# A change to a kernel

A Trainium2 kernel in raw Bass for eight cores. Each change is traced through the code before it is run; then its result is given, and at the end why.

## The inputs

From the reference program:

~~~python
kernel_name = 'mk_prb_d1_jaxref_2048_d7b596'
def setup_inputs(seed: int = 0):
    np.random.seed(seed)
    _w = jnp.asarray
    def _L0_attn_setup():
        import jax, jax.numpy as jnp
        import numpy as np
        B, S, D = (2, 2048, 2048)
        N_HEADS, N_KV_HEADS = (16, 4)
        HEAD_DIM = D // N_HEADS
        def _apply_rope(xh, positions):
            Dh = xh.shape[-1]
            half = Dh // 2
            freqs = 1.0 / 10000.0 ** (jnp.arange(half, dtype=jnp.float32) / half)
            angles = positions[:, None].astype(jnp.float32) * freqs[None, :]
            cos, sin = (jnp.cos(angles), jnp.sin(angles))
            xp = xh.reshape(*xh.shape[:-1], half, 2)
            x0, x1 = (xp[..., 0], xp[..., 1])
            r0 = x0 * cos - x1 * sin
            r1 = x0 * sin + x1 * cos
            return jnp.stack([r0, r1], axis=-1).reshape(xh.shape)
        key = jax.random.key(seed)
        ks = jax.random.split(key, 5)
        x = jax.random.normal(ks[0], (B, S, D), dtype=jnp.float32)
        W_q = jax.random.normal(ks[1], (D, D), dtype=jnp.float32) * 0.02
        W_k = jax.random.normal(ks[2], (D, N_KV_HEADS * HEAD_DIM), dtype=jnp.float32) * 0.02
        W_v = jax.random.normal(ks[3], (D, N_KV_HEADS * HEAD_DIM), dtype=jnp.float32) * 0.02
        W_o = jax.random.normal(ks[4], (D, D), dtype=jnp.float32) * 0.02
        return {'x': x, 'W_q': W_q, 'W_k': W_k, 'W_v': W_v, 'W_o': W_o}
    _L0_attn_in = _L0_attn_setup()
    def _L0_ffn_setup():
        import jax, jax.numpy as jnp
        import numpy as np
        HIDDEN = 2048
        INTER = 8192
        B, S = (4, 1024)
        def _qmatmul(x, w_int8, scale):
            y = jnp.einsum('bsh,ho->bso', x, w_int8.astype(x.dtype))
            return y * scale
        key = jax.random.key(seed)
        ks = jax.random.split(key, 7)
        x = jax.random.normal(ks[0], (B, S, HIDDEN), dtype=jnp.float32)
        w_gate = jax.random.randint(ks[1], (HIDDEN, INTER), -128, 128, dtype=jnp.int32).astype(jnp.int8)
        w_up = jax.random.randint(ks[2], (HIDDEN, INTER), -128, 128, dtype=jnp.int32).astype(jnp.int8)
        w_down = jax.random.randint(ks[3], (INTER, HIDDEN), -128, 128, dtype=jnp.int32).astype(jnp.int8)
        s_gate = jax.random.uniform(ks[4], (INTER,), dtype=jnp.float32) * 0.02 + 0.001
        s_up = jax.random.uniform(ks[5], (INTER,), dtype=jnp.float32) * 0.02 + 0.001
        s_down = jax.random.uniform(ks[6], (HIDDEN,), dtype=jnp.float32) * 0.02 + 0.001
        return {'x': x, 'w_gate': w_gate, 'w_up': w_up, 'w_down': w_down, 's_gate': s_gate, 's_up': s_up, 's_down': s_down}
    _L0_ffn_in = _L0_ffn_setup()
    _d = {
        "L0_attn_x": _L0_attn_in["x"],
        "L0_attn_W_q": _L0_attn_in["W_q"],
        "L0_attn_W_k": _L0_attn_in["W_k"],
        "L0_attn_W_v": _L0_attn_in["W_v"],
        "L0_attn_W_o": _L0_attn_in["W_o"],
        "L0_ffn_w_gate": _L0_ffn_in["w_gate"],
        "L0_ffn_w_up": _L0_ffn_in["w_up"],
        "L0_ffn_w_down": _L0_ffn_in["w_down"],
        "L0_ffn_s_gate": _L0_ffn_in["s_gate"],
        "L0_ffn_s_up": _L0_ffn_in["s_up"],
        "L0_ffn_s_down": _L0_ffn_in["s_down"],
    }
    _x0 = _d["L0_attn_x"]
    _d["L0_attn_x"] = jax.random.normal(jax.random.fold_in(jax.random.key(seed), 1), (8, 2048, 2048), dtype=_x0.dtype)
    del _x0
    return _d
~~~

## The kernel

This version passes the check below. Parts that the changes do not touch are left out, as marked.

~~~python
import contextlib
import math
import numpy as np
import concourse.bass as bass
import concourse.mybir as mybir
from concourse.bass_utils import run_bass_kernel_spmd
F32 = mybir.dt.float32
BF16 = mybir.dt.bfloat16
I8 = mybir.dt.int8
AF = mybir.ActivationFunctionType
ALU = mybir.AluOpType
AX = mybir.AxisListType
S = 2048
D = 2048
H = 16
G = 4
DC = 16
HB = 8
NT = 4
TS = 512
# ... lines 21 to 31 stand in the diff
        self.h = h
        self.n = 0
def build_program():
    nc = bass.Bass("TRN2", target_bir_lowering=False)
    dt = nc.dram_tensor
    x_nat = dt("x_nat", [S, D], F32, kind="ExternalInput").ap()
    xTd = dt("xT", [D, S], F32, kind="ExternalInput").ap()
    wqd = dt("wq", [H, 128, DC, 128], F32, kind="ExternalInput").ap()
# ... lines 40 to 48 stand in the diff
    cosd = dt("cosT", [128, S], F32, kind="ExternalInput").ap()
    sind = dt("sinT", [128, S], F32, kind="ExternalInput").ap()
    idd = dt("ident", [128, 128], F32, kind="ExternalInput").ap()
    outd = dt("outT", [D, S], F32, kind="ExternalOutput").ap()
    xscr = dt("xn_scr", [2, 128, DC, TS], BF16).ap()
    qscr = dt("q_scr", [H, NT, 128, TS], BF16).ap()
# ... lines 55 to 61 stand in the diff
        for tok in tokens:
            if tok is None:
                continue
            sem, val = tok
            if val > 0 and waited[eng].get(id(sem), 0) < val:
                waited[eng][id(sem)] = val
                streams[eng].append(lambda e, h=sem.h, v=val: e.wait_ge(h, v))
    stack = contextlib.ExitStack()
    with stack:
        mksem = lambda name: Sem(stack.enter_context(nc.semaphore(name)))
        done_by = {"t": mksem("s_t"), "v": mksem("s_v"), "s": mksem("s_s"), "g": mksem("s_g")}
        def op(eng, build):
            sem = done_by[eng]
            sem.n += 1
            streams[eng].append(lambda e, b=build, h=sem.h: b(e).then_inc(h, 1))
            return (sem, sem.n)
        def dma(eng, lane, build):
            lane.n += 16
            streams[eng].append(lambda e, b=build, h=lane.h: b(e).then_inc(h, 16))
            return (lane, lane.n)
        def mm(out, lhsT, rhs, start, stop):
            streams["t"].append(lambda t, o=out, l=lhsT, r=rhs, a=start, z=stop: t.matmul(
                o, l, r, start=a, stop=z, skip_group_check=True))
        def mm_last(out, lhsT, rhs, start, stop):
            return op("t", lambda t, o=out, l=lhsT, r=rhs, a=start, z=stop: t.matmul(
                o, l, r, start=a, stop=z, skip_group_check=True))
        top = [nc.sbuf_base + 31 & ~31]
        def place(name, shape, dtype, offset=None):
            size = 4 if dtype == F32 else 2
            for n in shape[1:]:
                size *= n
            if offset is None:
                offset = top[0]
                top[0] += size + 31 & ~31
            return nc.alloc_sbuf_tensor_at(name, shape, dtype, offset=offset)
# ... lines 97 to 100 left out
        KB = 1024
        ones = place("ones", [128, 128], BF16)
        sgh = place("sgh", [128, IC], F32)
        sgu = place("sgu", [128, IC], F32)
        sd_sb = place("sd_sb", [128, DC], F32)
        isq_sb = place("isq_sb", [128, 1], F32)
# ... lines 107 to 114 stand in the diff
        a_sm = region(14 * KB)
        a_ring = region(28 * KB)
        assert top[0] <= nc.sbuf_usable_end, (top[0], nc.sbuf_usable_end)
        ring = [place("ring%d" % i, [128, DC, 128], BF16, a_ring + 4 * KB * i) for i in range(RING)]
        wab = [place("wab%d" % i, [128, 7, HB, 128], BF16, a_ring + 14 * KB * i) for i in range(2)]
# ... lines 120 to 143 left out
        qmaxs = small("qmaxs", [128, G, H // G, NT])
        st6 = [small("st6_%d" % i, [128, 4, 6]) for i in range(2)]
        mv = [small("mv%d" % i, [128, 2, 2]) for i in range(2)]
# ... lines 147 to 176 stand in the diff
        l_wv = mksem("l_wv")
        l_cs = lanes("cs", NT)
        l_kst = lanes("kst", 2)
        l_vst = lanes("vst", 2)
        l_spill = lanes("spill", 2)
        l_xop = mksem("l_xop")
# ... lines 183 to 193 stand in the diff
                self.loaded, self.used = [], []
            def request(self, n):
                while len(self.loaded) <= min(n, len(self.sources) - 1):
                    k = len(self.loaded)
                    i = (self.first + k) % RING
                    wait("g", *([self.used[k - RING]] if k >= RING else self.gates[i]))
                    self.loaded.append(dma("g", l_ring[i], lambda g, d=ring[i], s=self.sources[k]: g.dma_start(
                        d[:], s)))
            def take(self, n):
                wait("t", self.loaded[n])
                return ring[(self.first + n) % RING]
            def release(self, n, done):
# ... lines 206 to 242 stand in the diff
        id_loaded = dma("g", l_id, lambda g: g.dma_start(ident[:], idd))
        wait("s", consts)
# ... lines 245 to 258 left out
        proj = Blocks([wkd[g] for g in range(G)] + [wqd[h] for h in range(H)], 1, [[]] * RING)
# ... lines 260 to 299 left out
        def ln_transpose(i, halves):
            t, sub = i // 4, i % 4
            wait("t", rows_ready[i])
            for half in range(2):
# ... lines 304 to 311 left out
                dst = xn[t][:, half * 8:half * 8 + 8, sub * 128:sub * 128 + 128]
# ... lines 313 to 322 left out
        spilled = [None, None]
        m_free = [None]
        av_free = [None]
        s_free = [None, None]
        with contextlib.ExitStack() as pro:
# ... lines 328 to 337 left out
            def norms(left):
                while len(behind) > left:
                    squared, k, dst = behind.pop(0)
                    wait("t", squared, m_free[0])
                    summed = mm_last(ps_m[:], ones[:], sqb[k][:], True, True)
                    sq_free[k] = summed
                    wait("v", summed)
                    m_free[0] = op("v", lambda v, d=dst: v.reduce_max(d, ps_m[:], axis=AX.X))
            def rotated(n, t, dst, biggest, between=()):
# ... lines 347 to 363 left out
                wait("s", freed, sq_free[r])
# ... lines 365 to 367 left out
                wait("g", freed, st_free[r])
# ... lines 369 to 372 left out
            def v_rows(t, sub, between=()):
                vb, tc = sub % 2, 4 * t + sub
                wait("t", wv_loaded, s_free[vb])
# ... lines 376 to 384 left out
                wait("y", s_free[vb])
# ... lines 386 to 413 left out
            stage = lambda t, j: (lambda: ln_stage(t, j))
# ... lines 415 to 433 left out
            for dst, src in ((sg_sb, sgd), (su_sb, sud), (sd_sb, sdd)):
                scales = dma("y", l_const, lambda y, d=dst, s=src: y.dma_start(d[:], s))
            groups = [(keys, 1, k) for k in range(4)] + [(v_rows, t, k) for t in (0, 1) for k in range(4)]
            groups += [(what, t, k) for t in (2, 3) for what in (keys, v_rows) for k in range(4)]
            for n, (what, t, k) in enumerate(groups):
# ... lines 439 to 442 left out
                if n == 11:
                    wait("g", x_loaded[15])
                    proj.request(RING - 1)
            wait("v", scales)
            op("v", lambda v: v.tensor_scalar_mul(sgh[:], sg_sb[:], 0.5))
# ... lines 448 to 457 stand in the diff
                    (XP7, xn[0], HB, xn[1], HB, ALU.add)]
            for h in range(H):
# ... lines 460 to 465 left out
                if h % 2 and sums:
                    slot, one, d1, two, d2, how = sums.pop(0)
                    xop_ready.append(op("v", lambda v, s=slot, a=one, i=d1, b=two, k=d2, f=how: v.tensor_tensor(
# ... lines 469 to 485 stand in the diff
                norms(0)
                wait("v", m_free[0])
                kmax_ready = op("v", lambda v: v.reduce_max(kmax[:], kmaxs[:], axis=AX.X))
                wait("v", kmax_ready)
                for g in range(G):
                    bias_ready = op("v", lambda v, g=g: v.tensor_scalar(
                        bias[:, g], qmaxs[:, g], kmax[:, g:g + 1], NEG_CBOUND, ALU.add, ALU.mult))
                wait("s", bias_ready)
# ... lines 494 to 513 stand in the diff
                done = mm_last(ps_f[bank][:], w[:, slot, HB - 1, :], X[:, x, HB - 1, :], False, stop)
                due, later[:] = later[:], []
                for f in due:
                    f()
                return done
            def on_u(build):
# ... lines 520 to 528 stand in the diff
                        th[k][:], src[:], AF.Tanh, scale=sgh[:, ic:ic + 1]))
                    def close():
                        wait("v", ready, tanh)
                        th_ready[k] = op("v", lambda v: v.scalar_tensor_tensor(
# ... lines 533 to 560 stand in the diff
                def freed(tok):
# ... lines 562 to 629 stand in the diff
        ao_free = [None, None]
        hl_free = [None]
        acc_free = [None, None]
        exp_used = [[], [], [], []]
        def attention(p):
            kv_ready = [None] * G
            qr_ready = [None, None]
            def load_kv(g):
                b = g % 2
                wait("y", *kv_free[b])
# ... lines 640 to 650 left out
            def weigh():
# ... lines 652 to 655 left out
                if i == 0:
                    wait("t", av_free[0])
# ... lines 658 to 672 left out
            def total(c):
                wait("t", c["parts"], m_free[0])
# ... lines 675 to 677 left out
            def invert(c, half):
                wait("v", hl_free[0])
                cols = slice(half * 256, half * 256 + 256)
                c["inverse"] = op("v", lambda v: v.reciprocal(ps_m[:, cols], ps_m[:, cols]))
            def normalise(c):
# ... lines 683 to 687 left out
                ao_free[j % 2] = dma("y", l_ao[j % 2], lambda y: y.dma_start(ascr[t, :, h, :], ao[j % 2][:]))
            ending = {2: split, 4: total, 5: lambda c: invert(c, 1), 6: normalise}
# ... lines 690 to 696 stand in the diff
                    wait("t", qr_ready[j % 2], kv_ready[g])
                    mm(ps_s[:, 0, :], kr[b][:, 256 * i:256 * i + 128], q[:], True, True)
                    done = mm_last(ps_s[:, 1, :], kr[b][:, 256 * i + 128:256 * i + 256], q[:], True, True)
                    wait("s", done, *exp_used[k])
# ... lines 701 to 712 left out
                    else:
                        eng = "v" if i < 4 else "g"
                        wait(eng, e, *((first_e, acc_free[j % 2]) if i == 1 else (summed,)))
                        one = expT[:, (k + 3) % 4, :] if i == 1 else acc[:]
                        summed = op(eng, lambda x, d=acc, o=one, kk=k: x.tensor_add(d[:], o, expT[:, kk, :]))
# ... lines 718 to 720 left out
                    if i == 7:
                        wait("g", summed)
                        summed = op("g", lambda x, d=acc: x.tensor_add(d[:, 0:TS], d[:, 0:TS], d[:, TS:]))
# ... lines 724 to 732 left out
                    yield
            closing = dict(pending, av=evacuate(weigh()))
            yield
# ... lines 736 to 889 stand in the diff
            @block_.tensor
            def _(t):
# ... lines 892 to 894 left out
            def _(v):
# ... lines 896 to 898 left out
            def _(s):
# ... lines 900 to 902 left out
            def _(g):
# ... lines 904 to 906 left out
            def _(y):
# ... lines 908 to 910 left out
def _host_layouts(W_q, W_k, W_v, W_o, wg, wu, wd, s_gate, s_up, s_down):
# ... lines 912 to 915 left out
    m["wq"] = np.ascontiguousarray(
        W_q[:, perm_q].reshape(DC, 128, H, 128).transpose(2, 1, 0, 3))
    m["wk"] = np.ascontiguousarray(
        W_k[:, perm_k].reshape(DC, 128, G, 128).transpose(2, 1, 0, 3))
# ... lines 920 to 932 stand in the diff
    idx = np.arange(64, dtype=np.float64)
    freqs = 1.0 / 10000.0 ** (idx / 64.0)
    ang = freqs[:, None] * np.arange(S, dtype=np.float64)[None, :]
# ... lines 936 to 961 left out
~~~

## The check

Each version is built for the chip and then run in the instruction-level simulator with its race detector on. The run must end, and the outputs must be finite and agree with the reference within bounds. A version can fail by a data race, a semaphore race, a deadlock, NaN or inf, wrong values, a read of memory that it has not written, or a refusal by the build. The simulator fills memory that was never written with NaN and refuses most reads of bytes that still belong to an earlier tile.

## Change 1, to the kernel above

~~~diff
--- before.py
+++ after.py
@@ -21,11 +21,14 @@
 IC = 64
 NP = 2
 RING = 7
+CH = 4
+UNITS = 96
 LEAD = 56
+TAIL = 112
 STEPS = 261
 NEG_CBOUND = -1.02 / (2.0 * math.sqrt(128.0))
 INV_SQRT_HD = 1.0 / math.sqrt(128.0)
-W11, W22, WS5, WS2, WS6, WS7, WS1 = range(7)
+W11, W22, WS2, WS5, WS6, WS7, WS1 = range(7)
 X11, X22, XP1, XM3, XM4, XP6, XP7 = range(7)
 class Sem:
     def __init__(self, h):
@@ -40,9 +43,9 @@
     wkd = dt("wk", [G, 128, DC, 128], F32, kind="ExternalInput").ap()
     wvd = dt("wv", [128, DC, 512], F32, kind="ExternalInput").ap()
     wod = dt("wo", [DC, 128, DC, 128], F32, kind="ExternalInput").ap()
-    wgd = dt("wg8", [IC // 2, 128, 4, HB, 128], I8, kind="ExternalInput").ap()
-    wud = dt("wu8", [IC // 2, 128, 4, HB, 128], I8, kind="ExternalInput").ap()
-    wdd = dt("wd8", [DC, 4, 128, DC, 128], I8, kind="ExternalInput").ap()
+    wgd = dt("wg8", [IC // 2, 128, 6, HB, 128], I8, kind="ExternalInput").ap()
+    wud = dt("wu8", [IC // 2, 128, 6, HB, 128], I8, kind="ExternalInput").ap()
+    wdd = dt("wd8", [CH * HB, 128, 6, HB, 128], I8, kind="ExternalInput").ap()
     sgd = dt("sg", [128, IC], F32, kind="ExternalInput").ap()
     sud = dt("su", [128, IC], F32, kind="ExternalInput").ap()
     sdd = dt("sd", [128, DC], F32, kind="ExternalInput").ap()
@@ -55,7 +58,6 @@
     kscr = dt("k_scr", [G, 128, S], BF16).ap()
     vscr = dt("v_scr", [128, G, DC, 128], BF16).ap()
     ascr = dt("a_scr", [NT, 128, H, TS], BF16).ap()
-    fscr = dt("f_scr", [NP, 128, IC, TS], BF16).ap()
     streams = {"t": [], "v": [], "s": [], "g": [], "y": []}
     waited = {k: {} for k in streams}
     def wait(eng, *tokens):
@@ -107,8 +109,7 @@
         kmaxs = place("kmaxs", [128, G, NT], F32)
         kmax = place("kmax", [128, G], F32)
         bias = place("bias", [128, G, H // G, NT], F32)
-        qr = [place("qr%d" % i, [128, TS], BF16) for i in range(2)]
-        fst = [place("fst%d" % i, [128, TS], BF16) for i in range(2)]
+        ost_2 = place("ost2", [128, 2, TS], F32)
         a_r = [region(64 * KB), region(64 * KB)]
         a_kv = region(16 * KB)
         a_et = region(16 * KB)
@@ -147,30 +148,29 @@
         std = [small("std%d" % i, [128, 2]) for i in range(2)]
         rstd = [small("rstd%d" % i, [128, 2]) for i in range(2)]
         nmr = [small("nmr%d" % i, [128, 2]) for i in range(2)]
-        xop = [place("xop%d" % p, [128, 7, HB, TS], BF16, a_r[p]) for p in range(NP)]
-        m2c = [place("m2c%d" % p, [128, TS], F32, a_r[p] + 56 * KB) for p in range(NP)]
-        usum = [place("usum%d" % p, [128, TS], F32, a_r[p] + 58 * KB) for p in range(NP)]
-        fuse_a = [place("fuse_a%d" % p, [128, IC, TS], BF16, a_r[1 - p]) for p in range(NP)]
+        xop = place("xop", [128, 7, HB, TS], BF16, a_r[0])
+        m2c = place("m2c", [128, TS], F32, a_r[0] + 56 * KB)
+        usum = place("usum", [128, TS], F32, a_r[0] + 58 * KB)
+        qr = [place("qr%d" % i, [128, TS], BF16, a_r[0] + 60 * KB + KB * i) for i in range(2)]
+        fop = place("fop", [128, 7, HB, TS], BF16, a_r[1])
+        ost = [place("ost%d" % i, [128, 2, TS], F32, a_r[1] + 56 * KB + 4 * KB * i) for i in range(2)] + [ost_2]
         kr = [place("kr%d" % i, [128, S], BF16, a_kv + 4 * KB * i) for i in range(2)]
         vt = [place("vt%d" % i, [128, DC, 128], BF16, a_kv + 8 * KB + 4 * KB * i) for i in range(2)]
         expT = place("expT", [128, 4, 2 * TS], BF16, a_et)
         th = [place("th%d" % i, [128, TS], F32, a_et + 8 * KB + 2 * KB * i) for i in range(4)]
         acc_0 = place("acc_0", [128, 2 * TS], F32, a_sm)
-        acc_1 = [place("acc_1%d" % p, [128, 2 * TS], F32, a_r[p] + 60 * KB) for p in range(NP)]
+        acc_1 = place("acc_1", [128, 2 * TS], F32, a_sm + 4 * KB)
         hi = place("hi", [128, TS], BF16, a_sm + 8 * KB)
         lo = place("lo", [128, TS], BF16, a_sm + 9 * KB)
         av_sb = place("av_sb", [128, TS], F32, a_sm + 10 * KB)
         ao = [place("ao%d" % i, [128, TS], BF16, a_sm + 12 * KB + KB * i) for i in range(2)]
-        fuse_b = [place("fuse_b%d" % p, [128, IC, TS], BF16, a_r[p]) for p in range(NP)]
         att = [place("att0", [128, H, TS], BF16, a_kv), place("att1", [128, H, TS], BF16, a_et)]
-        xT_sb = [place("xT_sb%d" % i, [128, TS], F32, a_sm + 2 * KB * i) for i in range(2)]
-        out_sb = [place("out_sb%d" % i, [128, TS], F32, a_sm + 4 * KB + 2 * KB * i) for i in range(2)]
         ps_s = stack.enter_context(nc.psum_tensor("ps_s", [128, 2, 512], F32))
         ps_av = stack.enter_context(nc.psum_tensor("ps_av", [128, 512], F32))
         ps_m = stack.enter_context(nc.psum_tensor("ps_m", [128, 512], F32))
         lanes = lambda name, n: [mksem("l_%s%d" % (name, i)) for i in range(n)]
         l_ring = lanes("ring", RING)
-        l_w = [lanes("wa", 3), lanes("wb", 3)]
+        l_w = [lanes("wa", 2), lanes("wb", 2)]
         l_x = lanes("x", 4)
         l_const = mksem("l_const")
         l_id = mksem("l_id")
@@ -183,11 +183,9 @@
         l_kv = lanes("kv", 2)
         l_qr = lanes("qr", 2)
         l_ao = lanes("ao", 2)
-        l_fst = lanes("fst", 2)
-        l_fb = lanes("fb", 4)
         l_att = lanes("att", 2)
-        l_xT = lanes("xT", 2)
-        l_out = lanes("out", 2)
+        l_init = mksem("l_init")
+        l_out = lanes("out", 3)
         class Blocks:
             def __init__(self, sources, first, gates):
                 self.sources, self.first, self.gates = sources, first, gates
@@ -206,37 +204,36 @@
                 assert n == len(self.used)
                 self.used.append(done)
                 self.request(n + RING)
+        units = []
+        for c in range(CH):
+            for i in range(c * HB, c * HB + HB):
+                units += [("gate", i)] * (i == 0 or i % HB > 0) + [("up", i)]
+            units += [("gate", c * HB + HB)] * (c + 1 < CH) + [("down", c * HB + j) for j in range(HB)]
+        assert len(units) == UNITS
+        quarters = {"gate": wgd, "up": wud, "down": wdd}
         w_free = [[None] * 4, [None] * 4]
         w_ready = [[None] * 4, [None] * 4]
-        PLAIN, SUM52, SUM67, DIFF = range(4)
+        PLAIN, CROSS, SUM67, DIFF = range(4)
+        first_set = [0]
+        def set_of(u):
+            return (u + first_set[0]) % 2
         def load_operands(u, k):
-            s, src = u % 2, (wud if u % 2 else wgd)[u // 2]
-            slot, first = {PLAIN: (W11, src[:, 0:4:3]), SUM52: (WS5, src[:, 0:4:2]), SUM67: (WS6, src[:, 0:2])}[k]
-            wait("g", w_free[s][k])
-            w_ready[s][k] = dma("g", l_w[s][k], lambda g: g.dma_start(wab[s][:, slot:slot + 2], first))
-        def add_operands(u, k):
-            s, src = u % 2, (wud if u % 2 else wgd)[u // 2]
-            slot, second = {SUM52: (WS5, src[:, 1:4:2]), SUM67: (WS6, src[:, 2:4])}[k]
-            wait("g", w_ready[s][k])
-            w_ready[s][k] = dma("g", l_w[s][k], lambda g: g.dma_start(
-                wab[s][:, slot:slot + 2], second, accum_op=ALU.add))
-        def subtract_operands(u):
-            s = u % 2
-            wait("v", w_ready[s][PLAIN], w_free[s][DIFF])
-            w_ready[s][DIFF] = op("v", lambda v: v.tensor_sub(wab[s][:, WS1], wab[s][:, W11], wab[s][:, W22]))
-        def free_after(used):
-            w_free[0][:] = used[-7:-3]
-            w_free[1][:] = used[-3:] + used[-1:]
-        def first_operands(stage):
-            if stage == 0:
-                for k in (PLAIN, SUM52, SUM67):
-                    load_operands(0, k)
-            elif stage == 1:
-                for k in (SUM52, SUM67):
-                    add_operands(0, k)
-            else:
-                for k in (PLAIN, SUM52, SUM67):
-                    load_operands(1, k)
+            s, (kind, i) = set_of(u), units[u]
+            src = quarters[kind][i][:, 2 * k:2 * k + 2]
+            wait("g", w_free[s][k], w_ready[s][SUM67])
+            w_ready[s][k] = dma("g", l_w[s][k], lambda g: g.dma_start(wab[s][:, 2 * k:2 * k + 2], src))
+        def sum_operands(u):
+            s = set_of(u)
+            w = wab[s]
+            wait("v", w_ready[s][PLAIN], w_ready[s][CROSS], w_free[s][SUM67])
+            w_ready[s][SUM67] = op("v", lambda v: v.tensor_add(w[:, WS6:WS7 + 1], w[:, W11:W22 + 1], w[:, WS2:WS5 + 1]))
+            wait("v", w_free[s][DIFF])
+            w_ready[s][DIFF] = op("v", lambda v: v.tensor_sub(w[:, WS1], w[:, W11], w[:, W22]))
+        def add_operands(u):
+            s, (kind, i) = set_of(u), units[u]
+            wait("g", w_ready[s][SUM67])
+            w_ready[s][CROSS] = dma("g", l_w[s][CROSS], lambda g: g.dma_start(
+                wab[s][:, WS2:WS5 + 1], quarters[kind][i][:, 4:6], accum_op=ALU.add))
         op("g", lambda g: g.memset(ones[:], 1.0))
         op("g", lambda g: g.memset(eps_sb[:], 1e-5))
         consts = op("g", lambda g: g.memset(isq_sb[:], INV_SQRT_HD))
@@ -448,10 +445,11 @@
             wait("v", (done_by["v"], done_by["v"].n))
             scale_tables = op("v", lambda v: v.tensor_mul(sgu[:], sgh[:], su_sb[:]))
             wait("v", scale_tables)
+            wait("s", scales)
             pair_rows = (rows_ready[15], rows_free[3], v_last)
             wait("s", *pair_rows)
             wait("v", *pair_rows)
-            X = xop[0]
+            X = xop
             xop_ready = []
             sums = [(XP1, xn[0], 0, xn[1], HB, ALU.add), (XM3, xn[1], 0, xn[1], HB, ALU.subtract),
                     (XM4, xn[0], HB, xn[0], 0, ALU.subtract), (XP6, xn[0], 0, xn[1], 0, ALU.add),
@@ -469,17 +467,18 @@
                         X[:, s], a[:, i:i + HB, :], b[:, k:k + HB, :], f)))
                 if h == 10:
                     op("s", lambda s: s.activation(spare[:, 1:2], isq_sb[:], AF.Exp))
+                if h == 10:
+                    w_free[0][:2] = proj.used[13:15]
+                    load_operands(0, PLAIN)
+                    load_operands(0, CROSS)
                 if h == 12:
-                    w_free[0][:] = proj.used[13:16] + [None]
-                    load_operands(0, PLAIN)
-                if h == 13:
-                    load_operands(0, SUM52)
-                    load_operands(0, SUM67)
-                if h == 14:
-                    first_operands(1)
-            free_after(proj.used)
-            subtract_operands(0)
-            first_operands(2)
+                    w_free[0][2:] = proj.used[15:17]
+                    sum_operands(0)
+                    add_operands(0)
+                init = dma("y", l_init, lambda y, d=h * 128: y.dma_start(outd[d:d + 128, :], xTd[d:d + 128, :]))
+            w_free[1][:] = proj.used[17:20] + proj.used[19:20]
+            load_operands(1, PLAIN)
+            load_operands(1, CROSS)
             pro_free = [[t_free[0]], [t_free[1]], list(bank_free[0]), list(bank_free[1])]
             av_free[0] = bank_free[2][0]
             def finish_norms():
@@ -494,20 +493,37 @@
                 wait("g", bias_ready)
         ps_f = [stack.enter_context(nc.psum_tensor("ps_f%d" % i, [128, 512], F32)) for i in range(4)]
         f_free = pro_free
+        ost_free = [None] * 3
+        ost_turn = [0]
+        out_last = {}
+        def take_ost():
+            b = ost_turn[0] % 3
+            ost_turn[0] += 1
+            return b
+        def add_to_output(p, dc, b, cols, written):
+            wait("g", written, out_last.get((p, dc), init))
+            t0 = 2 * p * TS
+            out_last[p, dc] = ost_free[b] = dma("g", l_out[b], lambda g: g.dma_start(
+                outd[dc * 128:dc * 128 + 128, t0 + cols.start * TS:t0 + cols.stop * TS].rearrange(
+                    "q (t s) -> q t s", s=TS), ost[b][:, cols], accum_op=ALU.add))
         th_free = [None] * 4
-        fst_free = [None, None]
-        fst_turn = [0]
         roles = [0, 1, 2, 3]
-        stored = [None, None]
-        def gate_up(p, pair_ready, blocks):
+        fop_ready = [None] * 7
+        fop_read = [None]
+        x_read = [None]
+        def ffn(p, pair_ready, blocks, hooks):
             wait("t", *pair_ready)
-            X, U, m2 = xop[p], usum[p], m2c[p]
+            U, m3 = usum, m2c
             th_ready = [None] * 4
-            m2_free, u_last = [None], [None]
+            m3_free, u_last = [None], [None]
             later = []
+            staged = {}
             def product(u, slot, piece, x, bank, start, stop, needs):
-                w = wab[u % 2]
-                wait("t", w_ready[u % 2][piece], *needs)
+                w = wab[set_of(u)]
+                X = fop if units[u][0] == "down" else xop
+                wait("t", w_ready[set_of(u)][piece], *needs)
+                if units[u][0] == "down":
+                    wait("t", fop_ready[x])
                 for d in range(HB - 1):
                     mm(ps_f[bank][:], w[:, slot, d, :], X[:, x, d, :], start and d == 0, False)
                     yield
@@ -520,9 +536,7 @@
                 wait("v", u_last[0])
                 u_last[0] = op("v", build)
                 return u_last[0]
-            def result(u, k, bank, ready, freed):
-                ic, up = 2 * (u // 2) + k // 2, u % 2
-                src = ps_f[bank]
+            def gate_result(ic, k, src, ready, freed):
                 def squash():
                     wait("s", ready, th_free[k])
                     tanh = op("s", lambda s: s.activation(
@@ -533,28 +547,48 @@
                             th[k][:], th[k][:], 1.0, src[:], ALU.add, ALU.mult))
                         freed(th_ready[k])
                     later.append(close)
-                if not up:
-                    if k in (0, 3):
-                        later.append(squash)
-                    else:
-                        squash()
-                    return
-                wait("v", ready, th_ready[k])
-                if k % 2 == 0:
-                    dst = fuse_a[p][:, ic, :]
+                if k in (0, 3):
+                    later.append(squash)
                 else:
-                    b = fst_turn[0] % 2
-                    fst_turn[0] += 1
-                    wait("v", fst_free[b])
-                    dst = fst[b][:]
+                    squash()
+            def up_result(ic, k, src, ready, freed):
+                i = ic // 2 % HB
+                wait("v", ready, th_ready[k], fop_read[0])
+                slot = {0: X11, 1: XP6, 2: XM4, 3: X22}[k]
                 th_free[k] = op("v", lambda v: v.scalar_tensor_tensor(
-                    dst, src[:], sgu[:, ic:ic + 1], th[k][:], ALU.mult, ALU.mult))
-                if k % 2 == 0:
-                    fuse_ready[ic] = th_free[k]
+                    fop[:, slot, i, :], src[:], sgu[:, ic:ic + 1], th[k][:], ALU.mult, ALU.mult))
+                fop_ready[slot] = th_free[k]
+                freed(th_free[k])
+                def combine(dst, one, two, how):
+                    wait("v", fop_ready[one], fop_ready[two])
+                    fop_ready[dst] = op("v", lambda v: v.tensor_tensor(
+                        fop[:, dst, i, :], fop[:, one, i, :], fop[:, two, i, :], how))
+                if k == 1:
+                    combine(XM3, XP6, X22, ALU.subtract)
+                if k == 2:
+                    combine(XP7, XM4, X22, ALU.add)
+                if k == 0:
+                    combine(XP1, X11, X22, ALU.add)
+                    combine(XP6, XP6, X11, ALU.add)
+                    combine(XM4, XM4, X11, ALU.subtract)
+            def down_result(j, k, src, ready, freed):
+                dc, tile = 2 * (j % HB) + k // 2, k % 2
+                def scale():
+                    b = staged[dc] = staged[dc] if dc in staged else take_ost()
+                    wait("s", ready, ost_free[b])
+                    written = op("s", lambda s: s.activation(
+                        ost[b][:, tile, :], src[:], AF.Identity, scale=sd_sb[:, dc:dc + 1]))
+                    freed(written)
+                    if tile == 0:
+                        add_to_output(p, dc, b, slice(0, 2), written)
+                        del staged[dc]
+                later.append(scale)
+            def result(u, k, bank, ready, freed):
+                kind, i = units[u]
+                if kind == "down":
+                    down_result(i, k, ps_f[bank], ready, freed)
                 else:
-                    wait("y", th_free[k])
-                    stored[b] = fst_free[b] = dma("y", l_fst[b], lambda y: y.dma_start(fscr[p, :, ic, :], fst[b][:]))
-                freed(th_free[k])
+                    (gate_result if kind == "gate" else up_result)(2 * i + k // 2, k, ps_f[bank], ready, freed)
             def from_u(u, k, bank, sign, done):
                 wait("v", done, u_last[0])
                 c = op("v", lambda v: v.tensor_tensor(ps_f[bank][:], ps_f[bank][:], U[:], sign))
@@ -562,68 +596,80 @@
                     f_free[bank] = [tok]
                 result(u, k, bank, c, freed)
             def to_u(u, k, bank, done):
+                take = lambda v: v.tensor_sub(U[:], U[:], ps_f[bank][:])
                 def freed(tok):
-                    f_free[bank] = [on_u(lambda v: v.tensor_sub(U[:], U[:], ps_f[bank][:]))]
+                    f_free[bank] = [tok if units[u][0] == "down" else on_u(take)]
+                if units[u][0] == "down":
+                    wait("v", done)
+                    done = on_u(take)
                 result(u, k, bank, done, freed)
-            for u in range(IC):
-                B, A, C, Dk = roles
-                free = w_free[u % 2]
-                more = u + 1 < IC
-                done = yield from product(u, WS2, 1, X11, B, True, False, f_free[B])
-                wait("s", done, m2_free[0])
-                copied = op("s", lambda s, b=B: s.activation(m2[:], ps_f[b][:], AF.Copy))
+            for u in range(UNITS):
+                A, B, C, Dk = roles
+                free = w_free[set_of(u)]
+                more = u + 1 < UNITS
+                done = yield from product(u, W11, PLAIN, XM3, A, True, False, f_free[A])
+                wait("s", done, m3_free[0])
+                copied = op("s", lambda s, b=A: s.activation(m3[:], ps_f[b][:], AF.Copy))
+                if not more:
+                    blocks.gates[3] = [done, w_ready[set_of(u)][DIFF]]
+                    blocks.request(2 + (set_of(u) == 1))
                 yield
-                done = yield from product(u, W11, 0, XM3, A, True, False, f_free[A])
+                done = yield from product(u, WS2, CROSS, X11, B, True, False, f_free[B])
+                wait("v", done, copied)
+                m2_read = m3_free[0] = on_u(lambda v, a=B: v.tensor_add(U[:], m3[:], ps_f[a][:]))
+                yield
+                done = yield from product(u, WS1, DIFF, XP1, C, True, True, f_free[C])
+                free[DIFF] = done
                 if not more:
-                    blocks.gates[3] = [done, w_ready[1][3]]
-                    blocks.request(2)
-                wait("v", done, copied)
-                m3_read = m2_free[0] = on_u(lambda v, a=A: v.tensor_add(U[:], m2[:], ps_f[a][:]))
+                    blocks.gates[3] = blocks.gates[3] + [done]
+                wait("v", done)
+                m1_read = on_u(lambda v, c=C: v.tensor_add(U[:], U[:], ps_f[c][:]))
                 if more:
-                    add_operands(u + 1, SUM52)
+                    sum_operands(u + 1)
+                    add_operands(u + 1)
                 yield
-                done = yield from product(u, WS1, 3, XP1, C, True, True, f_free[C])
-                free[3] = done
-                wait("v", done)
-                if more:
-                    subtract_operands(u + 1)
-                m1_read = on_u(lambda v, c=C: v.tensor_add(U[:], U[:], ps_f[c][:]))
+                done = yield from product(u, WS6, SUM67, XP6, Dk, True, True, f_free[Dk])
+                from_u(u, 3, Dk, ALU.subtract, done)
                 yield
-                done = yield from product(u, WS6, 2, XP6, Dk, True, True, f_free[Dk])
-                from_u(u, 3, Dk, ALU.subtract, done)
-                if more:
-                    add_operands(u + 1, SUM67)
+                done = yield from product(u, WS5, CROSS, X22, A, False, True, [copied])
+                free[CROSS] = m5_done = done
+                if u + 2 < UNITS:
+                    load_operands(u + 2, CROSS)
+                to_u(u, 1, A, done)
                 yield
-                done = yield from product(u, W22, 0, XM4, B, False, True, [copied])
-                free[0] = done
-                if u + 2 < IC:
+                done = yield from product(u, W22, PLAIN, XM4, B, False, True, [m2_read])
+                free[PLAIN] = done
+                if u + 2 < UNITS:
                     load_operands(u + 2, PLAIN)
+                if not more:
+                    if set_of(u):
+                        blocks.gates[4] = blocks.gates[5] = [done]
+                        blocks.request(5)
+                    else:
+                        blocks.gates[0] = blocks.gates[1] = [done]
+                        blocks.request(4)
                 to_u(u, 2, B, done)
                 yield
-                done = yield from product(u, WS5, 1, X22, A, False, True, [m3_read])
-                free[1] = done
-                if u + 2 < IC:
-                    load_operands(u + 2, SUM52)
+                done = yield from product(u, WS7, SUM67, XP7, C, True, True, [m1_read])
+                free[SUM67] = done
+                if u == UNITS - 2:
+                    for i in ((4, 5, 6), (0, 1, 2))[set_of(u + 1)]:
+                        blocks.gates[i] = [done]
                 if not more:
-                    blocks.gates[4] = blocks.gates[5] = [done]
-                    blocks.request(4)
-                to_u(u, 1, A, done)
-                yield
-                done = yield from product(u, WS7, 2, XP7, C, True, True, [m1_read])
-                free[2] = done
-                if u + 2 < IC:
-                    load_operands(u + 2, SUM67)
-                if u == IC - 2:
-                    blocks.gates[0] = blocks.gates[1] = blocks.gates[2] = [done]
-                if not more:
-                    blocks.gates[6] = [done]
+                    blocks.gates[6 if set_of(u) else 2] = [done]
                     blocks.request(RING - 1)
+                kind, i = units[u]
+                if kind == "down" and i % HB == HB - 1:
+                    fop_read[0] = done
+                if (kind, i) == ("up", IC // 2 - 1):
+                    x_read[0] = done
                 from_u(u, 0, C, ALU.add, done)
-                roles[:] = [Dk, B, A, C]
+                roles[:] = [Dk, A, B, C]
+                if u in hooks:
+                    hooks[u]()
                 yield
             while later:
                 later.pop(0)()
-            gate_up_done[0] = done
         kv_free = [[], []]
         qr_free = [None, None]
         avs_free = [None]
@@ -690,7 +736,7 @@
             for j in range(32):
                 g, r, t = j // 8, j % 8 // 2, 2 * p + j % 2
                 q, b = qr[j % 2], g % 2
-                acc, summed = (acc_0, acc_1[p])[j % 2], None
+                acc, summed = (acc_0, acc_1)[j % 2], None
                 for i in range(8):
                     k = (8 * j + i) % 4
                     wait("t", *s_free)
@@ -736,154 +782,95 @@
             for i in sorted(ending):
                 ending[i](closing)
                 yield
-        out_free = [None, None]
-        xT_free = [None, None]
-        gate_up_done = [None]
-        def project(p, tile, blocks, fuse, fuse_tokens, att_ready, hooks):
-            t0 = (2 * p + tile) * TS
-            xT_ready = [None, None]
-            n0 = 80 * tile
-            turn = [n0]
-            def load_xT(dc):
-                wait("y", xT_free[dc % 2])
-                xT_ready[dc % 2] = dma("y", l_xT[dc % 2], lambda y: y.dma_start(
-                    xT_sb[dc % 2][:], xTd[dc * 128:dc * 128 + 128, t0:t0 + TS]))
-            def down(dc):
-                bank = ps_f[dc % 4]
-                for part in range(4):
-                    n = turn[0]
-                    turn[0] += 1
-                    w = blocks.take(n)
-                    if part == 0:
-                        wait("t", *f_free[dc % 4])
-                    wait("t", *fuse_tokens(part))
+        def project(p, blocks, att_ready, hooks):
+            turn = 0
+            for dc in range(DC):
+                w = blocks.take(dc)
+                b = take_ost()
+                for tile in range(2):
+                    bank = turn % 4
+                    turn += 1
+                    wait("t", *f_free[bank], att_ready[tile])
                     for j in range(DC - 1):
-                        mm(bank[:], w[:, j, :], fuse[:, 16 * part + j, :], part == 0 and j == 0, False)
-                    done = mm_last(bank[:], w[:, DC - 1, :], fuse[:, 16 * part + 15, :], False, part == 3)
-                    blocks.release(n, done)
-                    if (dc, part) in hooks:
-                        hooks[dc, part]()
-                return done
-            def out(dc, down_done):
-                bank = (ps_s[:, 0, :], ps_s[:, 1, :], ps_av[:], ps_m[:])[dc % 4]
-                n = turn[0]
-                turn[0] += 1
-                w = blocks.take(n)
-                wait("t", *wo_free[dc % 4])
-                wait("t", *att_ready())
-                for j in range(DC - 1):
-                    mm(bank, w[:, j, :], att[tile][:, j, :], j == 0, False)
-                done = mm_last(bank, w[:, DC - 1, :], att[tile][:, DC - 1, :], False, True)
-                blocks.release(n, done)
-                b = dc % 2
-                wait("v", down_done, xT_ready[b], out_free[b])
-                f = op("v", lambda v: v.scalar_tensor_tensor(
-                    out_sb[b][:], ps_f[dc % 4][:], sd_sb[:, dc:dc + 1], xT_sb[b][:], ALU.mult, ALU.add))
-                f_free[dc % 4] = [f]
-                xT_free[b] = f
-                wait("v", f, done)
-                f = op("v", lambda v: v.tensor_add(out_sb[b][:], out_sb[b][:], bank))
-                wo_free[dc % 4] = [f]
-                wait("y", f)
-                out_free[b] = dma("y", l_out[b], lambda y: y.dma_start(
-                    outd[dc * 128:dc * 128 + 128, t0:t0 + TS], out_sb[b][:]))
-                return done
-            before = down(0)
-            load_xT(0)
-            for dc in range(1, DC):
-                now = down(dc)
-                load_xT(dc)
-                done = out(dc - 1, before)
-                before = now
-            return out(DC - 1, before)
+                        mm(ps_f[bank][:], w[:, j, :], att[tile][:, j, :], j == 0, False)
+                    done = mm_last(ps_f[bank][:], w[:, DC - 1, :], att[tile][:, DC - 1, :], False, True)
+                    wait("s", done, ost_free[b])
+                    written = op("s", lambda s, b=b, t=tile, k=bank: s.activation(ost[b][:, t, :], ps_f[k][:], AF.Copy))
+                    f_free[bank] = [written]
+                    if dc == DC - 1:
+                        add_to_output(p, dc, b, slice(tile, tile + 1), written)
+                        b = take_ost()
+                blocks.release(dc, done)
+                if dc < DC - 1:
+                    add_to_output(p, dc, b, slice(0, 2), written)
+                if dc in hooks:
+                    hooks[dc]()
+            return done
         last_pool = (done_by["g"], done_by["g"].n)
         stores = [(l, l.n) for l in (*l_kst, *l_vst, *l_spill)]
         wait("s", last_pool, *stores)
         wait("v", last_pool, (done_by["t"], done_by["t"].n), *stores, *xop_ready)
         wait("y", (done_by["v"], done_by["v"].n), *stores)
         pair_ready = xop_ready
-        s_free[:] = [tok for tok in s_free]
         for p in range(NP):
-            fuse_ready = [None] * IC
-            srcs = []
-            for tile in range(2):
-                for dc in range(DC + 1):
-                    srcs += [wdd[dc, part] for part in range(4)] if dc < DC else []
-                    srcs += [wod[dc - 1]] if dc else []
-            blocks = Blocks(srcs, 1, [None] * RING)
+            blocks = Blocks([wod[dc] for dc in range(DC)], 4 * p, [None] * RING)
             att_steps = attention(p)
             next(att_steps)
             n_mm = n_step = 0
-            for _ in gate_up(p, pair_ready, blocks):
+            att_ready = []
+            hooks = {}
+            if p + 1 < NP:
+                xop_ready = []
+                def load_raw():
+                    wait("y", x_read[0], *spilled)
+                    for slot, src in ((X11, xscr[0, :, 0:HB]), (XM4, xscr[0, :, HB:DC]),
+                                      (XM3, xscr[1, :, 0:HB]), (X22, xscr[1, :, HB:DC])):
+                        raw = dma("y", l_xop, lambda y, s=slot, f=src: y.dma_start(xop[:, s], f))
+                    xop_ready.append(raw)
+                def combine(dst, one, two, how):
+                    wait("v", *xop_ready)
+                    xop_ready.append(op("v", lambda v: v.tensor_tensor(xop[:, dst], xop[:, one], xop[:, two], how)))
+                def combined(*what):
+                    return lambda: combine(*what)
+                hooks = {UNITS - 7: load_raw}
+            for _ in ffn(p, pair_ready, blocks, hooks):
                 n_mm += 1
                 if p == 0 and n_mm == HB:
                     finish_norms()
-                while n_step < STEPS * (n_mm - LEAD) // (7 * HB * IC - LEAD):
+                while n_step < min(STEPS, STEPS * (n_mm - LEAD) // (7 * HB * UNITS - LEAD - TAIL)):
                     next(att_steps)
                     n_step += 1
-            assert n_step == STEPS
-            wo_free = [s_free, s_free, [av_free[0]], [m_free[0]]]
-            ends = {}
-            done_v = (done_by["v"], done_by["v"].n)
-            xT_free[:] = [done_v, done_v]
-            out_free[:] = [done_v, done_v]
-            att_stored = [(l, l.n) for l in l_ao]
-            last_t = (done_by["t"], done_by["t"].n)
-            def fetch_att(i, src):
-                def fetch():
-                    wait("y", done_v, last_t, *att_stored)
-                    ends[i] = dma("y", l_att[i], lambda y: y.dma_start(att[i][:], src))
-                return fetch
-            def fetch_fuse(a, dst, src):
-                def fetch():
-                    wait("y", done_v, last_t, *stored)
-                    ends["f", a // 16] = dma("y", l_fb[a // 16], lambda y: y.dma_start(dst, src))
-                return fetch
-            fetch_att(0, ascr[2 * p])()
-            hooks = {(2, 1): fetch_att(1, ascr[2 * p + 1])}
-            for k in range(8):
-                hooks[3 + k, 1] = fetch_fuse(8 * k, fuse_b[p][:, 8 * k:8 * k + 8, :], fscr[p, :, 8 * k:8 * k + 8, :])
-            done = project(p, 0, blocks, fuse_a[p], lambda part: fuse_ready[16 * part:16 * part + 16],
-                           lambda: [ends[0]], hooks)
-            kv_free[:] = [[done], [done]]
+                if n_step == STEPS and not att_ready:
+                    wait("y", *[(done_by[e], done_by[e].n) for e in "tvsg"], *[(l, l.n) for l in l_ao])
+                    for tile in range(2):
+                        att_ready.append(dma("y", l_att[tile], lambda y, t=tile, f=ascr[2 * p + tile]: y.dma_start(
+                            att[t][:], f)))
             hooks = {}
             if p + 1 < NP:
-                X2 = xop[p + 1]
-                xop_ready = []
-                def load_raw():
-                    wait("y", done, *spilled)
-                    for slot, src in ((X11, xscr[0, :, 0:HB]), (XM4, xscr[0, :, HB:DC]),
-                                      (XM3, xscr[1, :, 0:HB]), (X22, xscr[1, :, HB:DC])):
-                        raw = dma("y", l_xop, lambda y, s=slot, f=src: y.dma_start(X2[:, s], f))
-                    xop_ready.append(raw)
-                def combine(dst, one, two, how):
-                    wait("v", *xop_ready)
-                    xop_ready.append(op("v", lambda v: v.tensor_tensor(X2[:, dst], X2[:, one], X2[:, two], how)))
-                def combined(*what):
-                    return lambda: combine(*what)
-                hooks = {(0, 1): load_raw,
-                         (3, 3): combined(XP1, X11, X22, ALU.add),
-                         (4, 3): combined(XP6, X11, XM3, ALU.add),
-                         (5, 3): combined(XP7, XM4, X22, ALU.add),
-                         (6, 3): combined(XM3, XM3, X22, ALU.subtract),
-                         (7, 3): combined(XM4, XM4, X11, ALU.subtract)}
-            out_done = project(p, 1, blocks, fuse_b[p], lambda part: [ends["f", part]],
-                               lambda: [ends[1]], hooks)
+                def first_operands(u):
+                    load_operands(u, PLAIN)
+                    load_operands(u, CROSS)
+                def unit_0():
+                    first_set[0] = 1
+                    w_free[1][:2] = blocks.used[11:13]
+                    first_operands(0)
+                def sums_0():
+                    w_free[1][2:] = [blocks.used[13]] * 2
+                    sum_operands(0)
+                    add_operands(0)
+                def unit_1():
+                    w_free[0][:] = blocks.used[14:16] + blocks.used[9:11]
+                    first_operands(1)
+                hooks = {1: combined(XP1, X11, X22, ALU.add), 2: combined(XP6, X11, XM3, ALU.add),
+                         3: combined(XP7, XM4, X22, ALU.add), 4: combined(XM3, XM3, X22, ALU.subtract),
+                         5: combined(XM4, XM4, X11, ALU.subtract), 12: unit_0, 13: sums_0, 15: unit_1}
+            done = project(p, blocks, att_ready, hooks)
             if p + 1 < NP:
                 pair_ready = xop_ready
-                free_after(blocks.used)
-                for stage in range(3):
-                    first_operands(stage)
-                subtract_operands(0)
-                stores = [(l, l.n) for l in l_out]
-                last_v = (done_by["v"], done_by["v"].n)
-                wait("s", out_done, last_v)
-                wait("v", out_done, *stores)
-                wait("g", last_v, *stores)
-                f_free = [list(f) for f in f_free]
-                s_free[:] = [last_v]
-                av_free[0] = m_free[0] = last_v
-                exp_used = [[], [], [], []]
+                kv_free[:] = [[done], [done]]
+                wait("s", done)
+                wait("v", done)
+                wait("g", (done_by["v"], done_by["v"].n))
         for lane in l_out:
             wait("y", (lane, lane.n))
         with nc.Block() as block_:
@@ -920,13 +907,15 @@
     m["wv"] = np.ascontiguousarray(W_v.reshape(DC, 128, 512).transpose(1, 0, 2))
     m["wo"] = np.ascontiguousarray(
         W_o.reshape(DC, 128, DC, 128).transpose(2, 1, 0, 3))
-    quarters = lambda w: np.ascontiguousarray(
-        w.reshape(2, DC // 2, 128, IC // 2, 2, 128).transpose(3, 2, 4, 0, 1, 5)
-    ).reshape(IC // 2, 128, 4, DC // 2, 128)
-    m["wg8"] = quarters(wg)
-    m["wu8"] = quarters(wu)
-    m["wd8"] = np.ascontiguousarray(
-        wd.reshape(4, DC, 128, DC, 128).transpose(3, 0, 2, 1, 4))
+    def quarters(w):
+        w = w.transpose(0, 4, 1, 2, 3, 5)
+        return np.ascontiguousarray(np.stack(
+            [w[:, :, a, b] for a, b in ((0, 0), (1, 1), (1, 0), (0, 1), (1, 1), (0, 0))], axis=2))
+    inner = lambda w: quarters(w.reshape(2, HB, 128, IC // 2, 2, 128).transpose(3, 4, 0, 1, 2, 5))
+    m["wg8"] = inner(wg)
+    m["wu8"] = inner(wu)
+    m["wd8"] = quarters(wd.reshape(CH, HB, 2, 128, HB, 2, 128).transpose(0, 4, 5, 2, 1, 3, 6).reshape(
+        CH * HB, 2, 2, HB, 128, 128))
     m["sg"] = np.ascontiguousarray(s_gate.reshape(IC, 128).T)
     m["su"] = np.ascontiguousarray(s_up.reshape(IC, 128).T)
     m["sd"] = np.ascontiguousarray(s_down.reshape(DC, 128).T)
~~~

### Trace

1. The diff, in order.
 - Constants: CH, UNITS, TAIL; WS2=2 and WS5=3 swap.
 - DRAM: weights become six quarters per unit; `fscr` is gone.
 - SBUF: `qr` and `fst` leave the top and `ost_2` enters. `xop` is now one buffer in a_r[0]; `fop` and `ost` sit in a_r[1]; `acc_1` moves to a_sm+4K.
 - Semaphores: two lanes per weight set, `l_init`, three `l_out`.
 - Loading: `sum_operands` on the Vector engine, `add_operands` as an accumulating DMA.
 - Prologue: loads at h 10 and 12, `init` copies xT to outT.
 - FFN: 96 units, gate/up/down, seven products each.
 - `project`: 16 blocks, both tiles, output accumulated by DMA.
 - Host layouts.

2. Space. Removed: 2·1024 + 2·1024 = 4096 bytes. `ost_2` is 2·512·4 = 4096. Region 0: 56K, m2c to 58K, usum to 60K, qr to 62K of 64K. Region 1: 56K + 8K = 64K. a_sm: acc_0 0-4K, acc_1 4-8K, hi at 8K. All fit.

3. Is the algebra right? The host stacks (out half, in half) as A11, A22, A21, A12, then A22, A11. `WS6:WS7` = slots 0,1 + raw slots 2,3 = A11+A21, A22+A12. The later accumulate makes WS2 = A21+A22 and WS5 = A12+A11. With WS1 = A11-A22, U = m1+m2+m3. Then C22 = m6-U, C12 = m3+m5, C21 = m2+m4, and after two subtractions U = m1-m5-m4, C11 = m7+U. Expanding C11 gives A11·B11 + A12·B21. Correct.

4. Are the down operands right? Results arrive k=3,1,2,0. X22=B22; XP6 holds B12 and XM3=B12-B22; XM4 holds B21 and XP7=B21+B22; k=0 gives XP1, XP6=B12+B11, XM4=B21-B11. The overwrite of XP6 waits on `fop_ready[X11]`, a Vector count later than the XM3 op. `wdd` keeps contraction index 16c+2i+half, matching `ic=2*i+k//2`. Sums of two int8 are at most 256 in size, exact in bf16; activation sums round once more.

5. Weight hazards. The load of CROSS for u+2 waits `w_free[s][k], w_ready[s][SUM67]`: the WS5 product and the Vector read. The PLAIN load also needs the DIFF read finished: W22's product follows WS1's, which waited for DIFF. The accumulate waits `w_ready[s][SUM67]`, and that add waited for the CROSS load. So read-modify-write follows the first DMA's full count, as the Trainium skill's DMA page demands, and each lane has one DMA in flight.

6. Prologue ring overlap. Block k is in ring (1+k)%7: 13→0, 14→1, 15→2, 16→3, 17→4, 18→5, 19→6. wab0 slots 0-1, 2-3, 4-5, 6 lie in rings 0,1,2,3: `used[13:15]` and `used[15:17]` match. wab1 starts at 14K; PLAIN spans rings 3-4, CROSS 4-5, the rest 5-6: used 17, 18, 19, 19. Could the slices be short? At h=10 used[14] is needed, block 4+h, so its release must precede within the trip. The lines that release it are left out.

7. FFN to projection, p=0. Unit 94 is set 0, unit 95 set 1. Rings 0-2 are gated by WS7 of unit 94; ring 3 by unit 95's W11 and DIFF; request(3). Rings 4,5 follow W22, by which WS2, WS5 and WS6 are done. Ring 6 follows WS7. For p=1 `first`=4 and the sets flip: blocks 0-2 take rings 4-6, request(2); 3,4 take rings 0,1 after W22; 5,6 take rings 2,3 after WS7. Ring 3 carries WS1's `done` by the appended gate. Closed.

8. Projection to second FFN. Block k is in ring k%7. Set 1 PLAIN/CROSS need rings 3-4 and 4-5: used 11, 12. Sums need 5-6: used 13. Set 0 needs rings 0,1,2,3: used 14,15,9,10. These match `unit_0`, `sums_0`, `unit_1`, each run after the release.

9. PSUM banks with roles [0,1,2,3]. A: M3, copied by Scalar, M5 waits `copied`. B: M2, M4 waits `m2_read`. C: M1, then M7 waits `m1_read`. Next roles are [3,0,1,2]. The C result of a gate is squashed after the next unit's first product and closed after its second; that bank is Dk, used fourth. The k=1 close runs after the W22 product, before the k=2 take; the k=2 close after WS7, before C11 uses U. In down units the Vector take precedes the Scalar scale, through `done = on_u(take)`. The two engines never overlap on a bank.

10. fop and th lifetime. Units: gate0, up0, …, gate7, up7, gate8, down0-7, up8. Gate8 writes th after up7's `th_free`, and down units leave th alone. down0 waits each `fop_ready[x]`, a count covering all i. up8's first write waits `fop_read[0]`, the last down product.

11. Does `att[1]` overwrite live th or expT? Steps finish at n_mm = 5376-112 = 5264, two units before the end, all down. The Sync queue waits for every engine's count and `l_ao`. For p=1, Scalar and Vector wait `done`, and kv_free is `[done]`.

12. xop reload. Unit 87 is up31; `x_read` is its last product. The hook at 89 waits it and the spills. Four DMAs share `l_xop`, but only the final value is waited for. The combines read raw slots before overwriting them, each behind `*xop_ready`.

13. Output accumulation. `init` stands for all 16 copies, 256 on the lane. Each add waits `out_last.get((p, dc), init)`, so no two read-modify-writes meet on a row block; p=0 and p=1 columns differ. Staging: j takes b0 (odd dc), b1 (even), j+1 takes b2, then b0, already emitted. Scalar waits `ost_free[b]` before writing, so each `l_out` lane is also serial. At dc 15 each tile has its own buffer and both adds chain.

14. Early write of `qr` at a_r[0]+60K. The first load is issued after Sync waits for the Vector count and the stores; Vector ops of the h loop had waited `pair_rows`. Whether a norm buffer that `finish_norms` still reads lies there is in lines left out, so no finding is made.

15. Deadlock. Every token waited for belongs to an instruction appended earlier, also for output adds queued ahead of weight loads on the Pool queue. No cycle forms.

16. Weighing. No fault was found in printed lines. The riskiest new access is the accumulating DMA into `outd`, closed by the `out_last`/`init` wait. What remains is the left-out prologue placement and release, and the extra bf16 rounding of the down product. The forecast is a pass.

Verdict before the run: it passes the check (chance of passing: 80 in 100).

### Result

The version passed the check. It also gave the right result on a Trainium2 chip.

## Why change 1 passed

A near version failed with a data race:

~~~text
PsumBankConflict: PSUM bank conflict (core 0): DVE READ(ps_f3) and the earlier Activation READ(ps_f3) both use PSUM bank 7, partitions 0-31, and nothing orders them: the earlier instruction is Activation instruction #262 and engine DVE is only synchronized with Activation instructions through #259.
Prior Instruction I-26750 : ACT Activation out=[dt.float32@ost1_115_set+512:[[1024, 128], [1, 512]]] in=[dt.float32@ps_f3_set:[[512, 128], [1, 512]], 0, dt.float32@sd_sb_46_set:[[16, 128], [1, 1]], 0] func=ActivationFunctionType.Identity  update:S[s_s]++1
[cut]
~~~

From that version to this one:

~~~diff
--- before.py
+++ after.py
@@ -583,8 +583,5 @@
                         add_to_output(p, dc, b, slice(0, 2), written)
                         del staged[dc]
-                if k in (0, 3):
-                    later.append(scale)
-                else:
-                    scale()
+                later.append(scale)
             def result(u, k, bank, ready, freed):
                 kind, i = units[u]
@@ -600,7 +597,10 @@
                 result(u, k, bank, c, freed)
             def to_u(u, k, bank, done):
+                take = lambda v: v.tensor_sub(U[:], U[:], ps_f[bank][:])
                 def freed(tok):
-                    f_free[bank] = [tok, on_u(lambda v: v.tensor_sub(U[:], U[:], ps_f[bank][:]))]
-                wait("v", done)
+                    f_free[bank] = [tok if units[u][0] == "down" else on_u(take)]
+                if units[u][0] == "down":
+                    wait("v", done)
+                    done = on_u(take)
                 result(u, k, bank, done, freed)
             for u in range(UNITS):
~~~

The easiest place to break was a down unit's bank finished through `to_u`. Two engines read it: Scalar for the scaled result, and Vector for `v.tensor_sub(U[:], U[:], ps_f[bank][:])`.

The passing version orders them. For "down" it does `wait("v", done)` and then `done = on_u(take)`. `scale` then issues `wait("s", ready, ost_free[b])`, with `ready` being the Vector token. `f_free[bank] = [tok...]` holds the Scalar token, which comes after the take.

The near version emitted the Vector subtraction inside `freed`, after the Scalar activation. Vector had waited only for the matmul's `done`, never for `tok`, so both engines could read one bank together.

The message shows this: Activation #262, function Identity, scaled by `sd_sb`, reads `ps_f3` into `ost1` at +512 (tile 1). DVE reads bank 7 synchronized only through #259. The pair is likely the k=1 result, since the DVE instruction is cut.

The deciding rule is in the message and also in the Trainium skill's PSUM page: two engines on one bank and quadrant need ordering, even for two reads. In gate units `close` waits for `tanh` on Vector before the take. In up units no Scalar read of the result exists.

The trace in hindsight. The forecast was right. Step 9 decided it with "In down units the Vector take precedes the Scalar scale, through `done = on_u(take)`", which is the ordering the near version lacked.

Recounted: 96 units; up31 is unit 87 (25 + 24 + 24 units precede the last chunk's up24 at 73, plus 14); 7·8·96 = 5376, less 112 is 5264; the ring and block pairs of steps 6 to 8; the C11 expansion of step 3.

Steps 6 and 14 rested on left-out lines: the release before h=10 and whether a norm buffer lies where `qr` does. The pass settles both for the simulator. The correct result on the chip, reported separately, supports step 4's rounding and shows no collision harm in that run.

To carry over. When a Scalar activation and a Vector op both read one matmul result in PSUM, check that the second engine waits for the first engine's token, not only for the matmul's, and that the bank's next writer waits for the later of the two.
